# A change to a kernel

A Trainium2 kernel in raw Bass. Each change is traced through the code before it is run; then its result is given, and at the end why.

## The inputs

From the reference program:

~~~python
kernel_name = 'mk_prb_d1_jaxref_r4_6a2564'
_drawn_inputs = setup_inputs
def setup_inputs(seed: int=0):
    np.random.seed(seed)
    _w = jnp.asarray
    def _L0_attn_setup():
        import jax, jax.numpy as jnp
        import numpy as np
        B, T, D = (2, 512, 256)
        H, W = (16, 64)
        HD = D // H
        key = jax.random.key(seed)
        ks = jax.random.split(key, 5)
        s = 0.02
        return {'x': jax.random.normal(ks[0], (B, T, D), dtype=jnp.float32), 'Wqkv': jax.random.normal(ks[1], (3 * D, D), dtype=jnp.float32) * s, 'bqkv': jax.random.normal(ks[2], (3 * D,), dtype=jnp.float32) * s, 'Wo': jax.random.normal(ks[3], (D, D), dtype=jnp.float32) * s, 'bo': jax.random.normal(ks[4], (D,), dtype=jnp.float32) * s}
    _L0_attn_in = _L0_attn_setup()
    def _L0_ffn_setup():
        import jax, jax.numpy as jnp
        import numpy as np
        DIM = 256
        HIDDEN = 768
        SCALE = 1.0 / 127.0
        def _dequant(w_int, dtype):
            return w_int.astype(dtype) * jnp.asarray(SCALE, dtype)
        key = jax.random.key(seed)
        k_x, k_g, k_u, k_d = jax.random.split(key, 4)
        x = jax.random.normal(k_x, (4, 512, DIM), dtype=jnp.float32)
        w_gate = jax.random.randint(k_g, (HIDDEN, DIM), -127, 128, dtype=jnp.int32)
        w_up = jax.random.randint(k_u, (HIDDEN, DIM), -127, 128, dtype=jnp.int32)
        w_down = jax.random.randint(k_d, (DIM, HIDDEN), -127, 128, dtype=jnp.int32)
        return {'x': x, 'w_gate': w_gate, 'w_up': w_up, 'w_down': w_down}
    _L0_ffn_in = _L0_ffn_setup()
    _d = {'L0_attn_x': _L0_attn_in['x'], 'L0_attn_Wqkv': _L0_attn_in['Wqkv'], 'L0_attn_bqkv': _L0_attn_in['bqkv'], 'L0_attn_Wo': _L0_attn_in['Wo'], 'L0_attn_bo': _L0_attn_in['bo'], 'L0_ffn_w_gate': _L0_ffn_in['w_gate'], 'L0_ffn_w_up': _L0_ffn_in['w_up'], 'L0_ffn_w_down': _L0_ffn_in['w_down']}
    _x0 = _d['L0_attn_x']
    _d['L0_attn_x'] = jax.random.normal(jax.random.fold_in(jax.random.key(seed), 1), (1, 4096, 256), dtype=_x0.dtype)
    del _x0
    return _d
def setup_inputs(seed=0):
    import zlib
    import numpy as np
    out = dict(_drawn_inputs(seed))
    spreads = {}
    factors = {'L0_attn_Wqkv': 64.0, 'L0_attn_bqkv': 64.0, 'L0_attn_Wo': 64.0, 'L0_attn_bo': 64.0}
    for name, (base, spread) in spreads.items():
        noise = np.random.default_rng([zlib.crc32(name.encode()), seed]).standard_normal(out[name].shape)
        drawn = base * np.exp(spread * noise) if base else spread * noise
        out[name] = jnp.asarray(drawn.astype(out[name].dtype))
    for name, factor in factors.items():
        out[name] = (out[name] * factor).astype(out[name].dtype)
    return out
~~~

## The kernel

This version passes the check below. Parts that the changes do not touch are left out, as marked.

~~~python
from contextlib import ExitStack
import numpy as np
import concourse.bass as bass
from concourse import mybir
ALU = mybir.AluOpType
ACT = mybir.ActivationFunctionType
AX = mybir.AxisListType
F32 = mybir.dt.float32
F32R = mybir.dt.float32r
BF16 = mybir.dt.bfloat16
I32 = mybir.dt.int32
P = 128
T, D, HID = 4096, 256, 768
H, HD, W = 16, 16, 64
CH = 256
NC = T // CH
TPC = CH // P
KT = D // P
HT = HID // P
NQ = 4
QH = H // NQ
ROWS = 6 * HD + 1
VALID = 6 * HD
AUG = 112
SELR = W + 3 * H
NEG = -1.0e38
EPS = 1e-5
QSCALE = 1.0 / float(np.sqrt(HD))
WSCALE = 1.0 / 127.0
VW = HD + 1
PRODUCTS = ((0, 0), (0, 1), (1, 0), (1, 1), (0, 2), (2, 0))
WQKV, WO, WG = 0, KT * 6, KT * 6 + KT * 2
WU = WG + KT * HT
WD = WU + KT * HT
NBLK = WD + HT * 2
def head_of(g):
    return 8 * (g % 2) + g // 2
def window_mask():
    r, s = np.arange(W)[:, None], np.arange(2 * W)[None, :]
    outside = ((s < W) & (s <= r)) | ((s >= W) & (s - W > r))
    return np.where(outside, NEG, 0.0).astype(np.float32)
def shape_constants():
# ... lines 43 to 52 left out
    return {
# ... lines 54 to 56 left out
        "mask4": np.tile(mask[:, None, :], (1, QH, 1)).astype(bf),
        "sel": sel.astype(bf),
        "left": left.astype(bf),
    }
def layer_program(nc, x, Wqkv, bqkv, Wo, bo, w_gate, w_up, w_down,
                  ident, identb, pair, mask4, sel, left, out):
    x_c = x.rearrange("a (c j p) d -> (a c) p j d", p=P, j=TPC)
    out_c = out.rearrange("a (c j p) d -> (a c) p j d", p=P, j=TPC)
    bq_cols = bqkv.rearrange("(m p) -> p m", p=P)
    bv_row = bqkv[2 * D:3 * D].rearrange("(a n) -> a n", a=1)
    bo_row = bo.rearrange("(a n) -> a n", a=1)
    scratch = nc.dram_tensor("qk_parts_dram", (2, 2, P, 3, 2, CH), BF16, kind="Internal").ap()
    with ExitStack() as ctx:
        def sb(name, shape, dt):
            return ctx.enter_context(nc.sbuf_tensor(name, shape, dt))
        def sem(name):
            return ctx.enter_context(nc.semaphore(name))
        def bank(name, dt=F32, n=512):
            return ctx.enter_context(nc.psum_tensor(name, [P, n], dt))
        ps_s = [bank(f"ps_s{i}") for i in range(2)]
        ps_t = [bank(f"ps_t{i}") for i in range(2)]
        ps_y = [bank(f"ps_y{i}") for i in range(2)]
        ps_d = [bank(f"ps_d{i}") for i in range(2)]
        identity = sb("identity", [P, P], F32)
        identity_b = sb("identity_b", [P, P], BF16)
        pair_eye = sb("pair_eye", [W, P], BF16)
        mask_quad = sb("mask_quad", [W, QH * P], BF16)
        mask_sel = sb("mask_sel", [SELR, H, P], BF16)
        minus_half = sb("minus_half", [P, TPC], F32)
        eps = sb("eps", [P, TPC], F32)
        one = sb("one", [P, H], F32)
        minus_one = sb("minus_one", [P, H], F32)
        bqk = sb("bqk", [P, 6], F32)
        bq_scaled = sb("bq_scaled", [P, 2], F32)
        bv = sb("bv", [P, D], F32)
        bo_rows = sb("bo_rows", [P, D], F32)
        w_hi = sb("w_hi", [P, NBLK, P], F32R)
        w_lo = sb("w_lo", [P, NBLK, P], F32R)
        raw_qkv = sb("raw_qkv", [P, 6, D], F32)
        raw_o = sb("raw_o", [P, 2, D], F32)
        raw_i = sb("raw_i", [P, 3, HT * D], I32)
        raw_f = raw_i[:].bitcast(F32)
# ... lines 99 to 110 left out
        qk_parts = sb("qk_parts", [P, 2, 3, 2 * CH], BF16)
        v_f = sb("v_f", [P, TPC * D], F32)
        v_win = sb("v_win", [P, 2, TPC, 2, 2, H, VW], BF16)
        q_aug = [sb(f"q_aug{i}", [AUG, H // 2, 2, CH], BF16) for i in range(2)]
        k_aug = [sb(f"k_aug{i}", [AUG, H // 2, 2, W + CH], BF16) for i in range(2)]
# ... lines 116 to 131 left out
        out_rows = sb("out_rows", [P, 2, TPC * D], F32)
        rest_sum = sb("rest_sum", [P, 1], F32)
        rest_squares = raw_f[:, 1:3].rearrange("p a n -> p (a n)").bitcast(BF16)[:, 0:(NBLK - WG) * P]
        ones_col = sb("ones_col", [P, 1], F32)
        rest_total = sb("rest_total", [1, 1], F32)
        first_fills = [(one[:], 1.0), (minus_one[:], -1.0), (eps[:], EPS), (minus_half[:], -0.5), (ones_col[:], 1.0)]
        dve_fills = [(k_aug[b][VALID:AUG], 0.0) for b in range(2)] + [(q_aug[b][VALID:ROWS], 1.0) for b in range(2)]
        dve_fills += [(k_aug[0][0:VALID, :, :, 0:W], 0.0), (k_aug[0][VALID:ROWS, :, :, 0:W], NEG)]
        NAUG = len(dve_fills)
        fills = [(v_win[W:P, 1, 1, :, 1, :, 0:HD], 0.0)]
        fills += [(v_win[:, b, j, part, :, :, HD:VW], (1.0, 0.0)[part]) for part in range(2) for b in range(2) for j in range(TPC)]
        NSET = len(first_fills) + len(fills)
        s_ident = sem("s_ident")
        s_const = sem("s_const")
        s_raw = [sem(f"s_raw{i}") for i in range(5)]
        s_set = sem("s_set")
        s_augset = sem("s_augset")
        s_bq = sem("s_bq")
        s_int = sem("s_int")
        s_wT = sem("s_wT")
        s_whi = sem("s_whi")
        s_wlo = sem("s_wlo")
        s_rest = sem("s_rest")
        s_restps = sem("s_restps")
        s_xin = [sem(f"s_xin{i}") for i in range(2)]
        s_stats = sem("s_stats")
# ... lines 158 to 166 left out
        s_qkhi = sem("s_qkhi")
        s_qkr = sem("s_qkr")
# ... lines 169 to 172 left out
        s_vlo = sem("s_vlo")
        s_store = [sem(f"s_store{i}") for i in range(2)]
        s_qaug = sem("s_qaug")
        s_kaug = sem("s_kaug")
# ... lines 177 to 195 left out
        s_yT = sem("s_yT")
        s_yhi = sem("s_yhi")
        s_ylo = sem("s_ylo")
        s_out = sem("s_out")
        s_res = sem("s_res")
        s_done = [sem(f"s_done{i}") for i in range(2)]
        NCONST = 8
        QA, KA, VA = 16 * 6, 16 * 13, 16 * 3
        def wait(eng, s, count):
            if not isinstance(count, int) or count > 0:
                eng.wait_ge(s, count)
        def value(eng, count):
            if isinstance(count, int):
                return count
            register = eng.alloc_register(f"count{nc.next_id()}")
            eng.reg_mov(register, count)
            return eng.snap(register, min_val=0)
        def sweep(eng, step):
            step(0, 0)
            step(1, 1)
            with eng.Fori(1, NC // 2 - 1) as i:
                step(2 * i, 0)
                step(2 * i + 1, 1)
            step(NC - 2, 0)
            step(NC - 1, 1)
        def is_last(c, n=1):
            return isinstance(c, int) and c >= NC - n
        def is_first(c):
            return isinstance(c, int) and c == 0
        def hidden_bank(m):
            return 0 if m == 2 else 1
        def slot_ahead(c, b, k):
            n = k + NQ + 1
            tile = TPC * c + n // NQ
            j = n // NQ
            if isinstance(c, int) and tile >= TPC * NC:
                return None
            return tile, j % TPC, (b if j < TPC else 1 - b), n % NQ
        max_cols_T = ps_s[1][:].bitcast(BF16)[0:SELR, 0:P]
        block = ctx.enter_context(nc.Block())
        @block.sync
        def _(sp):
            sp.dma_start(x_in[:, 0], x_c[0]).then_inc(s_xin[0], 16)
            sp.dma_start(identity[:], ident).then_inc(s_ident, 16)
            sp.dma_start(raw_qkv[:], Wqkv.rearrange("(o p) d -> p o d", p=P)).then_inc(s_raw[0], 16)
            sp.dma_start(x_in[:, 1], x_c[1]).then_inc(s_xin[1], 16)
            with nc.allow_non_contiguous_dma(reason="biases, once"):
                sp.dma_start(bqk[:], bq_cols).then_inc(s_const, 16)
            sp.dma_start(bv[:], bv_row.partition_broadcast(P)).then_inc(s_const, 16)
            sp.dma_start(bo_rows[:], bo_row.partition_broadcast(P)).then_inc(s_const, 16)
            sp.dma_start(identity_b[:], identb).then_inc(s_const, 16)
            sp.dma_start(pair_eye[:], pair).then_inc(s_const, 16)
            sp.dma_start(mask_quad[:].rearrange("r (h s) -> r h s", h=QH), mask4).then_inc(s_const, 16)
            sp.dma_start(mask_sel[:], sel).then_inc(s_const, 16)
            sp.dma_start(max_cols[:, 0:W], left).then_inc(s_const, 16)
            sp.dma_start(raw_o[:], Wo.rearrange("(o p) d -> p o d", p=P)).then_inc(s_raw[1], 16)
            for n, w in enumerate((w_gate, w_up, w_down)):
                sp.dma_start(raw_i[:, n].rearrange("p (o d) -> p o d", d=w.shape[1]),
                             w.rearrange("(o p) d -> p o d", p=P)).then_inc(s_raw[2 + n], 16)
            def lay_out_v(c, b):
                prev = 1 - b
                c1, t1, vw = value(sp, c + 1), value(sp, 8 * (c - 1)), value(sp, VA * c)
                wait(sp, s_pv, t1)
                sp.wait_ge(s_vhi, c1)
                sp.wait_ge(s_vlo, c1)
                wait(sp, s_vwin, vw)
                sp.dma_start(v_win[W:P, b, :, :, 0], v_win[0:W, b, :, :, 1]).then_inc(s_vwin, 16)
                sp.dma_start(v_win[0:W, b, 1, :, 0], v_win[W:P, b, 0, :, 1]).then_inc(s_vwin, 16)
                sp.dma_start(v_win[0:W, b, 0, :, 0], v_win[W:P, prev, 1, :, 1]).then_inc(s_vwin, 16)
            def store_parts(c, b, which):
                split, aug = value(sp, 2 * c + which + 1), value(sp, (QA * c, KA * c - 16)[which])
                sp.wait_ge(s_qkmid, split)
                sp.wait_ge(s_qklo, split)
                wait(sp, (s_qaug, s_kaug)[which], aug)
                sp.dma_start(scratch[b, which].rearrange("p a m t -> p (a m t)"),
                             qk_parts[:, which].rearrange("p a n -> p (a n)")).then_inc(s_store[which], 16)
            def lay_out_qk(c, b):
                prev = 1 - b
                t1, st = value(sp, 8 * (c - 1)), value(sp, 16 * (c + 1))
                wait(sp, s_t, t1)
                if isinstance(c, int) and c < 2:
                    sp.wait_ge(s_augset, NAUG)
                if not is_first(c):
                    sp.dma_start(k_aug[b][:, :, :, 0:W], k_aug[prev][:, :, :, CH:CH + W]).then_inc(s_kaug, 16)
                for which in range(2):
                    sp.wait_ge(s_store[which], st)
                    for n, parts in enumerate(PRODUCTS):
                        rows = slice(HD * n, HD * n + HD)
                        src = scratch[b, which, :, parts[which]].rearrange("(h d) m t -> d h m t", d=HD)
                        if which == 0:
                            sp.dma_start(q_aug[b][rows].rearrange("d h m t -> d h (m t)"),
                                         src.rearrange("d h m t -> d h (m t)")).then_inc(s_qaug, 16)
                        else:
                            for m in range(2):
                                sp.dma_start(k_aug[b][rows, :, m, W:W + CH], src[:, :, m]).then_inc(s_kaug, 16)
            def step(c, b):
                c0, c1 = value(sp, c), value(sp, c + 1)
                if not is_last(c, 2):
                    sp.wait_ge(s_xbo, c1)
                    sp.wait_ge(s_xn, c1)
                    sp.dma_start(x_in[:, b], x_c[c + 2]).then_inc(s_xin[b], 16)
                if not is_last(c):
                    store_parts(c + 1, 1 - b, 1)
                    lay_out_qk(c + 1, 1 - b)
                    lay_out_v(c + 1, 1 - b)
                if not is_first(c):
                    sp.wait_ge(s_res, c0)
                    sp.dma_start(out_c[c - 1], out_rows[:, 1 - b].rearrange("p (j d) -> p j d", j=TPC)) \
                        .then_inc(s_done[1 - b], 16)
                if not is_last(c, 2):
                    store_parts(c + 2, b, 0)
# ... lines 307 to 318 left out
        def _(pe):
            def dense(dst, stat_hi, stat_lo, mov_hi, mov_lo, first, last):
                pairs = [(stat_hi, mov_hi), (stat_lo, mov_hi), (stat_hi, mov_lo)]
                pairs = [(a, m) for a, m in pairs if a is not None and m is not None]
# ... lines 323 to 336 left out
            def transpose_weights(n):
                for i in range(4):
                    src, come = blocks[4 * n + i]
                    if come < 2:
                        pe.wait_ge(s_raw[come], 16)
                    else:
                        pe.wait_ge(s_int, come - 1)
                    mm = pe.transpose(ps_d[n % 2][:, i * P:(i + 1) * P], src, identity[:])
                mm.then_inc(s_wT, 1)
            def transpose_x(c):
                pe.wait_ge(s_xn, c + 1)
                for k in range(KT):
                    for j in range(TPC):
                        mm = pe.transpose(ps_d[1][:, k * CH + j * P:k * CH + (j + 1) * P],
                                          xn[:, j, k * P:(k + 1) * P], identity[:])
                mm.then_inc(s_xT, 1)
            def project(c, b, q_or_k, bank=0):
                for m in range(2):
                    for k in range(KT):
                        blk = WQKV + k * 6 + 2 * q_or_k + m
                        mm = dense(ps_d[bank][:, m * CH:(m + 1) * CH], w_hi[:, blk], w_lo[:, blk],
                                   xT_hi[:, b, k], xT_lo[:, b, k], k == 0, k == KT - 1)
                mm.then_inc(s_proj, 1)
            def project_v(c, b):
                for j in range(TPC):
                    for k in range(KT):
                        blk = WQKV + k * 6 + 4
                        tok = slice(j * P, (j + 1) * P)
                        mm = dense(ps_d[0][:, j * D:(j + 1) * D], xT_hi[:, b, k, tok], xT_lo[:, b, k, tok],
                                   w_hi[:, blk:blk + 2].rearrange("p a n -> p (a n)"),
                                   w_lo[:, blk:blk + 2].rearrange("p a n -> p (a n)"), k == 0, k == KT - 1)
                mm.then_inc(s_proj, 1)
            def transpose_y(c):
                pe.wait_ge(s_y, 4 * (c + 1))
                for k in range(KT):
                    for j in range(TPC):
                        mm = pe.transpose(ps_d[0][:, k * CH + j * P:k * CH + (j + 1) * P],
                                          y[:, j, k * P:(k + 1) * P], identity[:])
                mm.then_inc(s_yT, 1)
            def output(c, b, j, exact):
                dst = ps_d[0][:, j * D:(j + 1) * D]
# ... lines 378 to 413 left out
            def transpose_max(t):
                pe.wait_ge(s_nm, 5 * (t + 1))
                pe.transpose(max_cols_T, max_cols[:], identity_b[:]).then_inc(s_mT, 1)
# ... lines 417 to 502 left out
            def step(c, b, exact):
                for k in range(TPC * NQ):
                    j, u = k // NQ, k % NQ
                    t = TPC * c + j
                    ahead = slot_ahead(c, b, k)
                    if u == 0:
                        pe.wait_ge(s_mrow, t + 1)
                    if ahead is not None:
                        if k == NQ - 1:
                            pe.wait_ge(s_qaug, QA * (c + 2))
                            pe.wait_ge(s_kaug, KA * (c + 2) - 16)
                        scores_by_query(*ahead)
                    scores_by_key(t, j, b, u)
                    if u == NQ - 1 and not (is_last(c) and j == 1):
                        transpose_max(t + 1)
                    fillers(c, b, k, exact)
                    if k == 1:
                        pe.wait_ge(s_vwin, VA * (c + 1))
                    if k > 0:
                        before = k - 1
                        weighted_v(TPC * c + before // NQ, before // NQ, b, before % NQ)
                    elif not is_first(c):
                        weighted_v(t - 1, 1, 1 - b, NQ - 1)
# ... lines 526 to 538 left out
                    output(NC - 1, 1, j, exact)
            pe.wait_ge(s_ident, 16)
            for n in range(3):
                if n == 2:
                    pe.wait_ge(s_wlo, 1)
                transpose_weights(n)
            pe.wait_ge(s_wlo, 2)
            transpose_x(0)
            pe.wait_ge(s_xhi, 1)
            pe.wait_ge(s_xlo, 1)
            pe.wait_ge(s_wlo, 3)
            project(0, 0, 0)
            project(0, 0, 1, bank=1)
# ... lines 552 to 562 left out
            for n in range(4, NBLK // 4):
# ... lines 564 to 568 left out
                transpose_weights(n)
            pe.wait_ge(s_const, 16 * NCONST)
            pe.wait_ge(s_qaug, QA)
            pe.wait_ge(s_kaug, KA - 16)
            pe.wait_ge(s_augset, NAUG)
            for u in range(NQ):
                scores_by_query(0, 0, 0, u)
            scores_by_query(1, 1, 0, 0)
            pe.wait_ge(s_wlo, NBLK // 4)
            pe.wait_ge(s_set, len(first_fills))
            pe.wait_ge(s_rest, 1)
            pe.matmul(ps_t[0][0:1, 0:1], rest_sum[:], ones_col[:], start=True, stop=True).then_inc(s_restps, 1)
            transpose_max(0)
            pe.wait_ge(s_rest, 2)
# ... lines 583 to 589 left out
        def _(act):
            def f32(ap):
                return ap.bitcast(F32)
            def normalise(c, b):
                act.wait_ge(s_ln, 4 * (c + 1))
                wait(act, s_xT, c)
                for j in range(TPC):
                    ins = act.activation(xn[:, j], x_in[:, b, j], ACT.Identity, scale=rstd[:, j:j + 1], bias=shift[:, j:j + 1])
                ins.then_inc(s_xn, 1)
            def x_high(c, b):
                act.wait_ge(s_xT, c + 1)
                wait(act, s_gu, HT * (c - 1))
                act.activation(xT_hi[:, b].rearrange("p k t -> p (k t)"), ps_d[1][:], ACT.Copy).then_inc(s_xhi, 1)
            def qk_out(c, which, bank=0):
                act.wait_ge(s_proj, 3 * c + which + 1)
                wait(act, s_qklo, 2 * (c - 1) + which + 1)
                for m in range(2):
                    bias = bq_scaled[:, m:m + 1] if which == 0 else bqk[:, 2 + m:3 + m]
                    act.activation(qk_f[:, which, m * CH:(m + 1) * CH], ps_d[bank][:, m * CH:(m + 1) * CH],
                                   ACT.Identity, bias=bias, scale=(QSCALE, 1.0)[which]).then_inc(s_qkf, 1)
            def y_high(c):
                act.wait_ge(s_yT, c + 1)
                wait(act, s_out, c)
                act.activation(yT_hi[:], ps_d[0][:], ACT.Copy).then_inc(s_yhi, 1)
# ... lines 614 to 628 left out
            def h_high(c, b, m):
                act.wait_ge(s_hf, HT * c + m + 1)
                wait(act, s_out, c - 1)
                act.activation(h_hi[:, b, m], h_f[:, m % 2], ACT.Copy).then_inc(s_hhi, 1)
            def max_out(t, j):
                act.wait_ge(s_mT, t + 1)
                wait(act, s_t, NQ * (t - 1))
                act.activation(max_rows[:, j], max_cols_T, ACT.Copy).then_inc(s_mrow, 1)
            def step(c, b):
                nb = 1 - b
                for k in range(TPC * NQ):
                    j, u = k // NQ, k % NQ
                    t = TPC * c + j
                    if k < 4:
                        for m in ((1,), (2, 3), (4,), (5,))[k]:
                            h_high(c, b, m)
                    elif k == 6 and not is_last(c):
                        h_high(c + 1, nb, 0)
                    exponentials(t, u)
                    if u == NQ - 1 and not (is_last(c) and j == 1):
                        max_out(t + 1, 1 - j)
                    if k == 4 and not is_last(c, 2):
                        x_high(c + 2, b)
                    if k == 2 and not is_first(c):
                        y_high(c - 1)
                    p_high(t, u)
                    if k == 0:
                        gate_tanh(c, 2)
                        gate_tanh(c, 3)
                    elif k == 1:
                        gate_tanh(c, 4)
                    elif k == 2:
                        gate_tanh(c, 5)
                    elif k == 3 and not is_last(c, 2):
                        normalise(c + 2, b)
                    elif k == 5:
                        if not is_last(c, 2):
                            qk_out(c + 2, 0)
                        if not is_last(c):
                            gate_tanh(c + 1, 0)
                    elif k == 6 and not is_last(c, 2):
                        qk_out(c + 2, 1)
                    elif k == 7 and not is_last(c):
                        gate_tanh(c + 1, 1)
            def weights_high(n):
                act.wait_ge(s_wT, n + 1)
                act.activation(w_hi[:, 4 * n:4 * n + 4].rearrange("p a n -> p (a n)"), ps_d[n % 2][:],
                               ACT.Copy).then_inc(s_whi, 1)
            normalise(0, 0)
            for n in range(3):
                weights_high(n)
            x_high(0, 0)
            act.wait_ge(s_const, 16 * NCONST)
            act.activation(bq_scaled[:], bqk[:, 0:2], ACT.Copy, scale=QSCALE).then_inc(s_bq, 1)
            act.wait_ge(s_bq, 1)
            qk_out(0, 0)
            qk_out(0, 1, bank=1)
            weights_high(3)
            normalise(1, 1)
            x_high(1, 1)
            qk_out(1, 0)
# ... lines 690 to 702 left out
        def _(dve):
            def f32(ap):
                return ap.bitcast(F32)
            def moments(c, b):
                dve.wait_ge(s_xin[b], 16 * ((c - b) // 2 + 1) if isinstance(c, int) else 8 * (c - b) + 16)
                wait(dve, s_ln, 4 * c)
                for j in range(TPC):
                    ins = dve.bn_stats(stats[:, j], x_in[:, b, j])
                ins.then_inc(s_stats, 1)
            def mean_and_variance(c):
                for j in range(TPC):
                    ins = dve.bn_aggr(meanvar[:, j], stats[:, j])
                ins.then_inc(s_mv, 1)
            def x_low(c, b):
                dve.wait_ge(s_xhi, c + 1)
                dve.tensor_tensor(xT_lo[:, b].rearrange("p k t -> p (k t)"), ps_d[1][:],
                                  f32(xT_hi[:, b].rearrange("p k t -> p (k t)")), ALU.subtract).then_inc(s_xlo, 1)
            def qk_high(c, which):
                dve.wait_ge(s_qkf, 4 * c + 2 * which + 2)
                wait(dve, s_store[which], 16 * c)
                dve.tensor_copy(qk_parts[:, which, 0], qk_f[:, which]).then_inc(s_qkhi, 1)
            def qk_middle(c, which):
                dve.wait_ge(s_qkr, 2 * c + which + 1)
                dve.tensor_copy(qk_parts[:, which, 1], qk_f[:, which]).then_inc(s_qkmid, 1)
            def v_high(c, b):
                dve.wait_ge(s_proj, 3 * c + 3)
                if is_first(c):
                    dve.wait_ge(s_const, 16 * NCONST)
                wait(dve, s_vlo, c)
                dve.tensor_tensor(v_f[:].rearrange("p (j n) -> p j n", j=TPC), ps_d[0][:].rearrange("p (j n) -> p j n", j=TPC),
                                  bv[:].rearrange("p (a n) -> p a n", a=1).to_broadcast([P, TPC, D]), ALU.add).then_inc(s_vf, 1)
                dve.wait_ge(s_vf, c + 1)
                wait(dve, s_pv, 8 * (c - 1))
                wait(dve, s_vwin, VA * c)
                dve.tensor_copy(v_win[:, b, :, 0, 1, :, 0:HD], v_f[:].rearrange("p (j h d) -> p j h d", j=TPC, h=H)).then_inc(s_vhi, 1)
            def y_low(c):
                dve.wait_ge(s_yhi, c + 1)
                dve.tensor_tensor(yT_lo[:], ps_d[0][:], f32(yT_hi[:]), ALU.subtract).then_inc(s_ylo, 1)
            def residual(c, b):
                dve.wait_ge(s_out, c + 1)
                dve.wait_ge(s_xbo, c + 1)
                wait(dve, s_done[b], 16 * ((c - b) // 2) if isinstance(c, int) else 8 * (c - b))
                dve.tensor_tensor(out_rows[:, b], ps_d[0][:], x_bo[:, b].rearrange("p j d -> p (j d)"), ALU.add).then_inc(s_res, 1)
            def maxima(t, j, u):
                n = NQ * t + u
                dve.wait_ge(s_s, n + 1)
                if u == 0:
                    wait(dve, s_nm, 5 * (t - 1))
                dve.tensor_reduce(row_max[:, j, QH * u:QH * u + QH], ps_s[u % 2][:].rearrange("p (h s) -> p h s", h=QH),
                                  AX.X, ALU.max).then_inc(s_max, 1)
            def p_low(t, u):
                n = NQ * t + u
                dve.wait_ge(s_phi, n + 1)
                dve.tensor_tensor(p_lo[:, u % 2], p_f[:, u % 2], p_hi[:, u % 2], ALU.subtract).then_inc(s_plo, 1)
            def hidden(c, m):
                dve.wait_ge(s_tanh, HT * c + m + 1)
                src = ps_d[hidden_bank(m)]
                dve.scalar_tensor_tensor(tanh_g[:, m % 2], tanh_g[:, m % 2], 1.0, src[:, 0:CH], ALU.add, ALU.mult).then_inc(s_gt, 1)
                dve.wait_ge(s_gt, HT * c + m + 1)
                wait(dve, s_hhi, HT * c + m - 1)
                dve.scalar_tensor_tensor(h_f[:, m % 2], tanh_g[:, m % 2], 0.5 * WSCALE ** 3, src[:, CH:2 * CH],
                                         ALU.mult, ALU.mult).then_inc(s_hf, 1)
            def h_low(c, b, m):
                dve.wait_ge(s_hhi, HT * c + m + 1)
                dve.tensor_tensor(h_lo[:, b, m], h_f[:, m % 2], f32(h_hi[:, b, m]), ALU.subtract).then_inc(s_hlo, 1)
            def normalise_y(c, t, j, n8):
                dve.wait_ge(s_pv, NQ * t + 2 * n8 + 2)
                if n8 == 0 and j == 0:
                    wait(dve, s_yT, c)
                v = ps_y[n8][:, 0:8 * 2 * VW].rearrange("p (h m a v) -> p h m a v", h=4, m=2, a=2)
                for half in range(2):
                    rows = slice(half * W, (half + 1) * W)
                    ins = dve.reciprocal(recip[rows, n8].rearrange("p (h m) -> p h m", m=2), v[rows, :, :, half, HD])
                ins.then_inc(s_rec, 1)
                dve.wait_ge(s_rec, 2 * t + n8 + 1)
                for half in range(2):
                    rows = slice(half * W, (half + 1) * W)
                    dst = y[rows, j].rearrange("p (m h d) -> p h m d", m=2, h=8)[:, 4 * n8:4 * n8 + 4]
                    r = recip[rows, n8].rearrange("p (h m a) -> p h m a", m=2, a=1).to_broadcast([W, 4, 2, HD])
                    ins = dve.tensor_tensor(dst, v[rows, :, :, half, 0:HD], r, ALU.mult)
                ins.then_inc(s_y, 1)
            def step(c, b):
                nb = 1 - b
                for k in range(TPC * NQ):
                    j, u = k // NQ, k % NQ
                    t = TPC * c + j
                    ahead = slot_ahead(c, b, k)
                    if ahead is not None:
                        maxima(ahead[0], ahead[1], ahead[3])
                    if k == 0 and not is_last(c):
                        if not is_first(c):
                            qk_middle(c + 1, 1)
                    if k == 1 and not is_first(c):
                        normalise_y(c - 1, t - 1, 1, 1)
                    elif k in (3, 7):
                        normalise_y(c, t, j, 0)
                    elif k == 5:
                        normalise_y(c, t - 1, 0, 1)
                    if k < 4:
                        for m in ((1,), (2, 3), (4,), (5,))[k]:
                            h_low(c, b, m)
                    elif k == 6 and not is_last(c):
                        h_low(c + 1, nb, 0)
                    if k == 7 and not is_last(c, 2):
                        qk_middle(c + 2, 0)
                        qk_high(c + 2, 1)
                    if k == 6 and not is_last(c, 2):
                        qk_high(c + 2, 0)
                    p_low(t, u)
                    if k == 0:
                        hidden(c, 2)
                        hidden(c, 3)
                    elif k == 1:
                        if not is_last(c):
                            v_high(c + 1, nb)
                        hidden(c, 4)
                        if not is_last(c, 2):
                            moments(c + 2, b)
                    elif k == 2:
                        if not is_first(c):
                            y_low(c - 1)
                        if not is_last(c, 2):
                            dve.wait_ge(s_stats, c + 3)
                        hidden(c, 5)
                        if not is_last(c, 2):
                            mean_and_variance(c + 2)
                    elif k == 4:
                        if not is_last(c, 2):
                            x_low(c + 2, b)
                        if not is_first(c):
                            residual(c - 1, nb)
                    elif k == 5 and not is_last(c):
                        hidden(c + 1, 0)
                    elif k == 7 and not is_last(c):
                        hidden(c + 1, 1)
            def weights_low(n):
                dve.wait_ge(s_whi, n + 1)
                span = slice(4 * n, 4 * n + 4)
                dve.tensor_tensor(w_lo[:, span].rearrange("p a n -> p (a n)"), ps_d[n % 2][:],
                                  f32(w_hi[:, span].rearrange("p a n -> p (a n)")), ALU.subtract).then_inc(s_wlo, 1)
            for tile, first_value in dve_fills[0:4]:
                dve.memset(tile, first_value).then_inc(s_augset, 1)
            dve.wait_ge(s_augset, 4)
            for tile, first_value in dve_fills[4:]:
                dve.memset(tile, first_value).then_inc(s_augset, 1)
            moments(0, 0)
            dve.wait_ge(s_stats, 1)
            mean_and_variance(0)
            for n in range(2):
                weights_low(n)
            weights_low(2)
            x_low(0, 0)
            qk_high(0, 0)
            qk_high(0, 1)
            dve.wait_ge(s_set, NSET)
            v_high(0, 0)
            qk_middle(0, 0)
            qk_middle(0, 1)
            moments(1, 1)
            dve.wait_ge(s_stats, 2)
            weights_low(3)
            mean_and_variance(1)
            for n in range(3):
                dve.wait_ge(s_raw[2 + n], 16)
                dve.tensor_copy(raw_f[:, n], raw_i[:, n]).then_inc(s_int, 1)
            x_low(1, 1)
            for which in range(2):
                qk_high(1, which)
            for which in range(2):
                qk_middle(1, which)
            for n in range(4, NBLK // 4):
                weights_low(n)
            for u in range(NQ):
                maxima(0, 0, u)
            maxima(1, 1, 0)
            dve.wait_ge(s_restps, 1)
            dve.tensor_copy(rest_total[:], ps_t[0][0:1, 0:1]).then_inc(s_rest, 1)
            hidden(0, 0)
            h_low(0, 0, 0)
# ... lines 882 to 887 left out
        def _(pool):
            def scale_and_shift(c, b):
                pool.wait_ge(s_mv, c + 1)
                wait(pool, s_xn, c)
                pool.tensor_tensor(var_eps[:], meanvar[:, :, 1], eps[:], ALU.add).then_inc(s_ln, 1)
                pool.tensor_tensor(neg_mean[:], meanvar[:, :, 0], minus_one[:, 0:TPC], ALU.mult).then_inc(s_ln, 1)
                pool.wait_ge(s_ln, 4 * c + 2)
                pool.tensor_tensor(rstd[:], var_eps[:], minus_half[:], ALU.pow).then_inc(s_ln, 1)
                pool.wait_ge(s_ln, 4 * c + 3)
                pool.tensor_tensor(shift[:], neg_mean[:], rstd[:], ALU.mult).then_inc(s_ln, 1)
            def split_qk(c, which):
                pool.wait_ge(s_qkhi, 2 * c + which + 1)
                pool.tensor_tensor(qk_f[:, which], qk_f[:, which], qk_parts[:, which, 0], ALU.subtract).then_inc(s_qkr, 1)
                pool.wait_ge(s_qkmid, 2 * c + which + 1)
                pool.tensor_tensor(qk_parts[:, which, 2], qk_f[:, which], qk_parts[:, which, 1], ALU.subtract).then_inc(s_qklo, 1)
            def v_low(c, b):
                pool.wait_ge(s_vhi, c + 1)
                pool.tensor_tensor(v_win[:, b, :, 1, 1, :, 0:HD], v_f[:].rearrange("p (j h d) -> p j h d", j=TPC, h=H),
                                   v_win[:, b, :, 0, 1, :, 0:HD], ALU.subtract).then_inc(s_vlo, 1)
            def add_bo(c, b):
                pool.wait_ge(s_xin[b], 16 * ((c - b) // 2 + 1) if isinstance(c, int) else 8 * (c - b) + 16)
                wait(pool, s_res, c - 1)
                pool.tensor_tensor(x_bo[:, b], x_in[:, b],
                                   bo_rows[:].rearrange("p (a n) -> p a n", a=1).to_broadcast([P, TPC, D]), ALU.add).then_inc(s_xbo, 1)
            def max_parts(t, j):
                base = 5 * t
                pool.wait_ge(s_max, NQ * (t + 1))
                wait(pool, s_mT, t)
                parts = [max_cols[:, W + H * n:W + H * (n + 1)] for n in range(3)]
                pool.tensor_tensor(neg_max[:], row_max[:, j], minus_one[:], ALU.mult).then_inc(s_nm, 1)
                pool.tensor_tensor(parts[0], row_max[:, j], minus_one[:], ALU.mult).then_inc(s_nm, 1)
                pool.wait_ge(s_nm, base + 2)
                pool.tensor_tensor(neg_max_rest[:], neg_max[:], parts[0], ALU.subtract).then_inc(s_nm, 1)
                pool.wait_ge(s_nm, base + 3)
                pool.tensor_tensor(parts[1], neg_max_rest[:], one[:], ALU.mult).then_inc(s_nm, 1)
                pool.wait_ge(s_nm, base + 4)
                pool.tensor_tensor(parts[2], neg_max_rest[:], parts[1], ALU.subtract).then_inc(s_nm, 1)
            def step(c, b):
                if not is_last(c):
                    v_low(c + 1, 1 - b)
                max_parts(TPC * c + 1, 1)
                if not is_last(c, 2):
                    scale_and_shift(c + 2, b)
                if not is_last(c):
                    add_bo(c + 1, 1 - b)
                if not is_last(c, 2):
                    split_qk(c + 2, 0)
                if not is_last(c):
                    max_parts(TPC * c + 2, 0)
                if not is_last(c, 2):
                    split_qk(c + 2, 1)
            def fill(n, tile, first_value):
                wait(pool, s_set, n)
                pool.memset(tile, first_value).then_inc(s_set, 1)
            for n, (tile, first_value) in enumerate(first_fills):
                fill(n, tile, first_value)
            pool.wait_ge(s_set, len(first_fills))
            scale_and_shift(0, 0)
            pool.wait_ge(s_ln, 4)
            for n, (tile, first_value) in enumerate(fills):
                fill(len(first_fills) + n, tile, first_value)
            pool.wait_ge(s_set, NSET)
            split_qk(0, 0)
            split_qk(0, 1)
            v_low(0, 0)
            scale_and_shift(1, 1)
            pool.wait_ge(s_const, 16 * NCONST)
            add_bo(0, 0)
            split_qk(1, 0)
            split_qk(1, 1)
            max_parts(0, 0)
            sweep(pool, step)
_INS = ["L0_attn_x", "L0_attn_Wqkv", "L0_attn_bqkv", "L0_attn_Wo", "L0_attn_bo",
        "L0_ffn_w_gate", "L0_ffn_w_up", "L0_ffn_w_down"]
def kernel(**inputs):
    import concourse.bacc as bacc
# ... lines 964 to 967 left out
    for name, a in named.items():
        arrays[f"in_{name}"] = a
        args.append(nc.dram_tensor(f"in_{name}", a.shape, mybir.dt.from_np(a.dtype), kind="ExternalInput").ap())
    out = nc.dram_tensor("out_rows_dram", (1, T, D), F32, kind="ExternalOutput").ap()
# ... lines 972 to 975 left out
~~~

## The check

Each version is built for the chip and then run in the instruction-level simulator with its race detector on. The run must end, and the outputs must be finite and agree with the reference within bounds. A version can fail by a data race, a semaphore race, a deadlock, NaN or inf, wrong values, a read of memory that it has not written, or a refusal by the build. The simulator fills memory that was never written with NaN and refuses most reads of bytes that still belong to an earlier tile.

## Change 1, to the kernel above

~~~diff
--- before.py
+++ after.py
@@ -28,7 +28,8 @@
 QSCALE = 1.0 / float(np.sqrt(HD))
 WSCALE = 1.0 / 127.0
 VW = HD + 1
-PRODUCTS = ((0, 0), (0, 1), (1, 0), (1, 1), (0, 2), (2, 0))
+PRODUCTS = ((0, 0), (0, 1), (0, 2), (1, 0), (1, 1), (2, 0))
+GROUPS = ((0, 3, 0), (3, 2, 1), (5, 1, 2))
 WQKV, WO, WG = 0, KT * 6, KT * 6 + KT * 2
 WU = WG + KT * HT
 WD = WU + KT * HT
@@ -62,10 +63,10 @@
                   ident, identb, pair, mask4, sel, left, out):
     x_c = x.rearrange("a (c j p) d -> (a c) p j d", p=P, j=TPC)
     out_c = out.rearrange("a (c j p) d -> (a c) p j d", p=P, j=TPC)
-    bq_cols = bqkv.rearrange("(m p) -> p m", p=P)
+    bqk_rows = bqkv[0:2 * D].rearrange("(m p) -> m p", p=P)
     bv_row = bqkv[2 * D:3 * D].rearrange("(a n) -> a n", a=1)
     bo_row = bo.rearrange("(a n) -> a n", a=1)
-    scratch = nc.dram_tensor("qk_parts_dram", (2, 2, P, 3, 2, CH), BF16, kind="Internal").ap()
+    scratch = nc.dram_tensor("qk_parts_dram", (2, 2, 3, P, 2 * CH), BF16, kind="Internal").ap()
     with ExitStack() as ctx:
         def sb(name, shape, dt):
             return ctx.enter_context(nc.sbuf_tensor(name, shape, dt))
@@ -86,7 +87,9 @@
         eps = sb("eps", [P, TPC], F32)
         one = sb("one", [P, H], F32)
         minus_one = sb("minus_one", [P, H], F32)
-        bqk = sb("bqk", [P, 6], F32)
+        bqk_in = sb("bqk_in", [4, P], F32)
+        bqk_rows_dh = sb("bqk_rows_dh", [4, P], F32)
+        bqk = sb("bqk", [P, 4], F32)
         bq_scaled = sb("bq_scaled", [P, 2], F32)
         bv = sb("bv", [P, D], F32)
         bo_rows = sb("bo_rows", [P, D], F32)
@@ -135,9 +138,13 @@
         ones_col = sb("ones_col", [P, 1], F32)
         rest_total = sb("rest_total", [1, 1], F32)
         first_fills = [(one[:], 1.0), (minus_one[:], -1.0), (eps[:], EPS), (minus_half[:], -0.5), (ones_col[:], 1.0)]
-        dve_fills = [(k_aug[b][VALID:AUG], 0.0) for b in range(2)] + [(q_aug[b][VALID:ROWS], 1.0) for b in range(2)]
-        dve_fills += [(k_aug[0][0:VALID, :, :, 0:W], 0.0), (k_aug[0][VALID:ROWS, :, :, 0:W], NEG)]
-        NAUG = len(dve_fills)
+        def pairs(ap):
+            return ap.bitcast(F32)
+        two_ones = float(np.array([1.0, 1.0], np.dtype("bfloat16")).view(np.float32)[0])
+        aug_fills = [(pairs(k_aug[b][VALID:AUG]), 0.0) for b in range(2)]
+        aug_fills += [(pairs(q_aug[b][VALID:ROWS]), two_ones) for b in range(2)]
+        aug_fills += [(pairs(k_aug[0][0:VALID, :, :, 0:W]), 0.0), (k_aug[0][VALID:ROWS, :, :, 0:W], NEG)]
+        NAUG = len(aug_fills)
         fills = [(v_win[W:P, 1, 1, :, 1, :, 0:HD], 0.0)]
         fills += [(v_win[:, b, j, part, :, :, HD:VW], (1.0, 0.0)[part]) for part in range(2) for b in range(2) for j in range(TPC)]
         NSET = len(first_fills) + len(fills)
@@ -146,6 +153,9 @@
         s_raw = [sem(f"s_raw{i}") for i in range(5)]
         s_set = sem("s_set")
         s_augset = sem("s_augset")
+        s_bqin = sem("s_bqin")
+        s_bqr = sem("s_bqr")
+        s_bqT = sem("s_bqT")
         s_bq = sem("s_bq")
         s_int = sem("s_int")
         s_wT = sem("s_wT")
@@ -199,8 +209,8 @@
         s_out = sem("s_out")
         s_res = sem("s_res")
         s_done = [sem(f"s_done{i}") for i in range(2)]
-        NCONST = 8
-        QA, KA, VA = 16 * 6, 16 * 13, 16 * 3
+        NCONST = 7
+        QA, KA, VA = 16 * 3, 16 * 4, 16 * 3
         def wait(eng, s, count):
             if not isinstance(count, int) or count > 0:
                 eng.wait_ge(s, count)
@@ -239,8 +249,7 @@
             sp.dma_start(identity[:], ident).then_inc(s_ident, 16)
             sp.dma_start(raw_qkv[:], Wqkv.rearrange("(o p) d -> p o d", p=P)).then_inc(s_raw[0], 16)
             sp.dma_start(x_in[:, 1], x_c[1]).then_inc(s_xin[1], 16)
-            with nc.allow_non_contiguous_dma(reason="biases, once"):
-                sp.dma_start(bqk[:], bq_cols).then_inc(s_const, 16)
+            sp.dma_start(bqk_in[:], bqk_rows).then_inc(s_bqin, 16)
             sp.dma_start(bv[:], bv_row.partition_broadcast(P)).then_inc(s_const, 16)
             sp.dma_start(bo_rows[:], bo_row.partition_broadcast(P)).then_inc(s_const, 16)
             sp.dma_start(identity_b[:], identb).then_inc(s_const, 16)
@@ -267,8 +276,7 @@
                 sp.wait_ge(s_qkmid, split)
                 sp.wait_ge(s_qklo, split)
                 wait(sp, (s_qaug, s_kaug)[which], aug)
-                sp.dma_start(scratch[b, which].rearrange("p a m t -> p (a m t)"),
-                             qk_parts[:, which].rearrange("p a n -> p (a n)")).then_inc(s_store[which], 16)
+                sp.dma_start(scratch[b, which].rearrange("a p n -> p a n"), qk_parts[:, which]).then_inc(s_store[which], 16)
             def lay_out_qk(c, b):
                 prev = 1 - b
                 t1, st = value(sp, 8 * (c - 1)), value(sp, 16 * (c + 1))
@@ -279,15 +287,14 @@
                     sp.dma_start(k_aug[b][:, :, :, 0:W], k_aug[prev][:, :, :, CH:CH + W]).then_inc(s_kaug, 16)
                 for which in range(2):
                     sp.wait_ge(s_store[which], st)
-                    for n, parts in enumerate(PRODUCTS):
-                        rows = slice(HD * n, HD * n + HD)
-                        src = scratch[b, which, :, parts[which]].rearrange("(h d) m t -> d h m t", d=HD)
+                    for first, many, q_part in GROUPS:
+                        rows = slice(HD * first, HD * (first + many))
                         if which == 0:
-                            sp.dma_start(q_aug[b][rows].rearrange("d h m t -> d h (m t)"),
-                                         src.rearrange("d h m t -> d h (m t)")).then_inc(s_qaug, 16)
+                            src = scratch[b, 0, q_part].rearrange("(a d h) n -> a d (h n)", a=1, d=HD).to_broadcast([many, HD, 8 * 2 * CH])
+                            sp.dma_start(q_aug[b][rows].rearrange("r h m t -> r (h m t)"), src).then_inc(s_qaug, 16)
                         else:
-                            for m in range(2):
-                                sp.dma_start(k_aug[b][rows, :, m, W:W + CH], src[:, :, m]).then_inc(s_kaug, 16)
+                            src = scratch[b, 1, 0:many].rearrange("a (d h) (m t) -> (a d) (h m) t", d=HD, m=2)
+                            sp.dma_start(k_aug[b][rows, :, :, W:W + CH].rearrange("r h m t -> r (h m) t"), src).then_inc(s_kaug, 16)
             def step(c, b):
                 c0, c1 = value(sp, c), value(sp, c + 1)
                 if not is_last(c, 2):
@@ -341,7 +348,11 @@
                         pe.wait_ge(s_raw[come], 16)
                     else:
                         pe.wait_ge(s_int, come - 1)
-                    mm = pe.transpose(ps_d[n % 2][:, i * P:(i + 1) * P], src, identity[:])
+                    dst = ps_d[n % 2][:, i * P:(i + 1) * P]
+                    if 4 * n + i < 6 * KT and (4 * n + i) % 6 < 4:
+                        dst = dst.rearrange("p (d h) -> p h d", d=HD)
+                        src = src.rearrange("p (a n) -> p a n", a=1)
+                    mm = pe.transpose(dst, src, identity[:])
                 mm.then_inc(s_wT, 1)
             def transpose_x(c):
                 pe.wait_ge(s_xn, c + 1)
@@ -542,6 +553,8 @@
                 if n == 2:
                     pe.wait_ge(s_wlo, 1)
                 transpose_weights(n)
+            pe.wait_ge(s_bqr, 1)
+            pe.transpose(ps_t[1][:, 0:4], bqk_rows_dh[:], identity[0:4, 0:4]).then_inc(s_bqT, 1)
             pe.wait_ge(s_wlo, 2)
             transpose_x(0)
             pe.wait_ge(s_xhi, 1)
@@ -675,12 +688,16 @@
                 act.activation(w_hi[:, 4 * n:4 * n + 4].rearrange("p a n -> p (a n)"), ps_d[n % 2][:],
                                ACT.Copy).then_inc(s_whi, 1)
             normalise(0, 0)
+            act.wait_ge(s_bqin, 16)
+            act.activation(bqk_rows_dh[:].rearrange("m (d h) -> m d h", d=HD), bqk_in[:].rearrange("m (h d) -> m d h", d=HD),
+                           ACT.Copy).then_inc(s_bqr, 1)
             for n in range(3):
                 weights_high(n)
             x_high(0, 0)
-            act.wait_ge(s_const, 16 * NCONST)
-            act.activation(bq_scaled[:], bqk[:, 0:2], ACT.Copy, scale=QSCALE).then_inc(s_bq, 1)
-            act.wait_ge(s_bq, 1)
+            act.wait_ge(s_bqT, 1)
+            act.activation(bqk[:], ps_t[1][:, 0:4], ACT.Copy).then_inc(s_bq, 1)
+            act.activation(bq_scaled[:], ps_t[1][:, 0:2], ACT.Copy, scale=QSCALE).then_inc(s_bq, 1)
+            act.wait_ge(s_bq, 2)
             qk_out(0, 0)
             qk_out(0, 1, bank=1)
             weights_high(3)
@@ -789,9 +806,6 @@
                     ahead = slot_ahead(c, b, k)
                     if ahead is not None:
                         maxima(ahead[0], ahead[1], ahead[3])
-                    if k == 0 and not is_last(c):
-                        if not is_first(c):
-                            qk_middle(c + 1, 1)
                     if k == 1 and not is_first(c):
                         normalise_y(c - 1, t - 1, 1, 1)
                     elif k in (3, 7):
@@ -803,11 +817,10 @@
                             h_low(c, b, m)
                     elif k == 6 and not is_last(c):
                         h_low(c + 1, nb, 0)
-                    if k == 7 and not is_last(c, 2):
+                    if k == 6 and not is_last(c, 2):
                         qk_middle(c + 2, 0)
+                    elif k == 7 and not is_last(c, 2):
                         qk_high(c + 2, 1)
-                    if k == 6 and not is_last(c, 2):
-                        qk_high(c + 2, 0)
                     p_low(t, u)
                     if k == 0:
                         hidden(c, 2)
@@ -831,45 +844,45 @@
                             x_low(c + 2, b)
                         if not is_first(c):
                             residual(c - 1, nb)
-                    elif k == 5 and not is_last(c):
-                        hidden(c + 1, 0)
-                    elif k == 7 and not is_last(c):
-                        hidden(c + 1, 1)
+                    elif k == 5:
+                        if not is_last(c, 2):
+                            qk_high(c + 2, 0)
+                        if not is_last(c):
+                            hidden(c + 1, 0)
+                    elif k == 7:
+                        if not is_last(c, 2):
+                            qk_middle(c + 2, 1)
+                        if not is_last(c):
+                            hidden(c + 1, 1)
             def weights_low(n):
                 dve.wait_ge(s_whi, n + 1)
                 span = slice(4 * n, 4 * n + 4)
                 dve.tensor_tensor(w_lo[:, span].rearrange("p a n -> p (a n)"), ps_d[n % 2][:],
                                   f32(w_hi[:, span].rearrange("p a n -> p (a n)")), ALU.subtract).then_inc(s_wlo, 1)
-            for tile, first_value in dve_fills[0:4]:
-                dve.memset(tile, first_value).then_inc(s_augset, 1)
-            dve.wait_ge(s_augset, 4)
-            for tile, first_value in dve_fills[4:]:
-                dve.memset(tile, first_value).then_inc(s_augset, 1)
             moments(0, 0)
             dve.wait_ge(s_stats, 1)
             mean_and_variance(0)
-            for n in range(2):
+            for n in range(3):
                 weights_low(n)
-            weights_low(2)
             x_low(0, 0)
             qk_high(0, 0)
+            moments(1, 1)
             qk_high(0, 1)
+            qk_middle(0, 0)
+            dve.wait_ge(s_stats, 2)
+            qk_middle(0, 1)
+            mean_and_variance(1)
+            weights_low(3)
             dve.wait_ge(s_set, NSET)
             v_high(0, 0)
-            qk_middle(0, 0)
-            qk_middle(0, 1)
-            moments(1, 1)
-            dve.wait_ge(s_stats, 2)
-            weights_low(3)
-            mean_and_variance(1)
-            for n in range(3):
-                dve.wait_ge(s_raw[2 + n], 16)
-                dve.tensor_copy(raw_f[:, n], raw_i[:, n]).then_inc(s_int, 1)
             x_low(1, 1)
             for which in range(2):
                 qk_high(1, which)
             for which in range(2):
                 qk_middle(1, which)
+            for n in range(3):
+                dve.wait_ge(s_raw[2 + n], 16)
+                dve.tensor_copy(raw_f[:, n], raw_i[:, n]).then_inc(s_int, 1)
             for n in range(4, NBLK // 4):
                 weights_low(n)
             for u in range(NQ):
@@ -895,9 +908,10 @@
                 pool.tensor_tensor(rstd[:], var_eps[:], minus_half[:], ALU.pow).then_inc(s_ln, 1)
                 pool.wait_ge(s_ln, 4 * c + 3)
                 pool.tensor_tensor(shift[:], neg_mean[:], rstd[:], ALU.mult).then_inc(s_ln, 1)
-            def split_qk(c, which):
+            def qk_rest(c, which):
                 pool.wait_ge(s_qkhi, 2 * c + which + 1)
                 pool.tensor_tensor(qk_f[:, which], qk_f[:, which], qk_parts[:, which, 0], ALU.subtract).then_inc(s_qkr, 1)
+            def qk_low(c, which):
                 pool.wait_ge(s_qkmid, 2 * c + which + 1)
                 pool.tensor_tensor(qk_parts[:, which, 2], qk_f[:, which], qk_parts[:, which, 1], ALU.subtract).then_inc(s_qklo, 1)
             def v_low(c, b):
@@ -931,11 +945,13 @@
                 if not is_last(c):
                     add_bo(c + 1, 1 - b)
                 if not is_last(c, 2):
-                    split_qk(c + 2, 0)
+                    qk_rest(c + 2, 0)
                 if not is_last(c):
                     max_parts(TPC * c + 2, 0)
                 if not is_last(c, 2):
-                    split_qk(c + 2, 1)
+                    qk_low(c + 2, 0)
+                    qk_rest(c + 2, 1)
+                    qk_low(c + 2, 1)
             def fill(n, tile, first_value):
                 wait(pool, s_set, n)
                 pool.memset(tile, first_value).then_inc(s_set, 1)
@@ -947,14 +963,27 @@
             for n, (tile, first_value) in enumerate(fills):
                 fill(len(first_fills) + n, tile, first_value)
             pool.wait_ge(s_set, NSET)
-            split_qk(0, 0)
-            split_qk(0, 1)
+            for n, (tile, first_value) in enumerate(aug_fills[0:4]):
+                wait(pool, s_augset, n)
+                pool.memset(tile, first_value).then_inc(s_augset, 1)
+            pool.wait_ge(s_augset, 4)
+            qk_rest(0, 0)
+            qk_rest(0, 1)
+            qk_low(0, 0)
+            qk_low(0, 1)
+            scale_and_shift(1, 1)
             v_low(0, 0)
-            scale_and_shift(1, 1)
+            pool.wait_ge(s_vlo, 1)
+            for n, (tile, first_value) in enumerate(aug_fills[4:]):
+                pool.wait_ge(s_augset, 4 + n)
+                pool.memset(tile, first_value).then_inc(s_augset, 1)
+            pool.wait_ge(s_augset, NAUG)
+            qk_rest(1, 0)
+            qk_rest(1, 1)
+            qk_low(1, 0)
+            qk_low(1, 1)
             pool.wait_ge(s_const, 16 * NCONST)
             add_bo(0, 0)
-            split_qk(1, 0)
-            split_qk(1, 1)
             max_parts(0, 0)
             sweep(pool, step)
 _INS = ["L0_attn_x", "L0_attn_Wqkv", "L0_attn_bqkv", "L0_attn_Wo", "L0_attn_bo",
~~~

### Trace

1. The hunks, in order.
   - `PRODUCTS` is reordered and `GROUPS` added.
   - `bq_cols` becomes `bqk_rows` [4,128]; `scratch` becomes (2,2,3,P,512).
   - New `bqk_in`, `bqk_rows_dh` [4,P]; `bqk` shrinks to [P,4].
   - `dve_fills` becomes `aug_fills` with float32 views, six entries.
   - New `s_bqin`, `s_bqr`, `s_bqT`; `NCONST` 7, `QA` 48, `KA` 64.
   - The bias DMA moves to `s_bqin`; `store_parts` and `lay_out_qk` use the new scratch layout.
   - `transpose_weights` permutes destination columns for q and k blocks; a bias transpose goes into `ps_t[1]`.
   - ACT permutes the bias and copies it out of `ps_t[1]`.
   - DVE moves `qk_high`, `qk_middle`, `moments(1, 1)`, `weights_low(3)` and the integer casts.
   - Pool splits `split_qk` into `qk_rest` and `qk_low`, and takes over the fills.

2. Product order. Rows 0..2 hold q part 0 with k parts 0,1,2; rows 3,4 hold q part 1 with k parts 0,1; row 5 holds q part 2 with k part 0. `GROUPS` says (first 0, many 3, q 0), (3, 2, 1), (5, 1, 2), and k always takes `0:many`. The same six pairs are summed, and both operands use the same row order.

3. Does the weight permutation match the scratch view? The destination `"p (d h) -> p h d"` walks h then d, so source row h*16+d lands in column d*8+h. The test `(4 * n + i) % 6 < 4` below 12 selects blocks 0-3 and 6-9, which are those that `WQKV + k * 6 + 2 * q_or_k + m` reads for q and k. V blocks 4, 5, 10, 11 stay in order. Projection output partition is then d*8+h. `"(a d h) n -> a d (h n)"` puts row d at stride 8*512 with h inside, giving (d, h, m, t), which is the `q_aug` order. For k, a has stride 128*512 = 65536 and d has 16 steps of 4096 = 65536, so `(a d)` merges; `(h m)` has stride 256 and merges. In `k_aug`, h stride 640 and m stride 320 merge too; both sides are [16*many, 16, 256]. The values agree.

4. The q DMA has source [many,16,4096] with a zero step and destination [16*many,4096]. Element counts are equal: 3*16*4096 = 48*4096. Whether the builder compares counts or shapes is not printed, so some risk of a refusal stays. The repeat is on the source side; the Trainium skill's DMA page allows a source to repeat and faults only repeated destinations. The destination steps partitions in dim 0 alone.

5. Bias path. `bqk_rows_dh[m, d*8+h]` takes `bqk_in[m, h*16+d]`, so it follows the weight order. PE waits `s_bqr` 1, and `s_ident` earlier, then transposes [4,128] against a [4,4] identity into `ps_t[1][:, 0:4]`. ACT waits `s_bqT` 1, makes two copies, then `s_bq` 2 before `qk_out`. Every column read, `2+m` at most 3, fits [P,4]. Could later score writes to `ps_t[1]` pass these reads? PE's scores follow `s_qaug` QA, which follows the store, `s_qklo`, `s_qkhi`, `s_qkf`, and thus ACT after `s_bq` 2. Ordered.

6. Counts. `s_const` has bv, bo_rows, identity_b, pair_eye, mask_quad, mask_sel and left: 7, as `NCONST` says. ACT's dropped `s_const` wait protected only `bqk`. Per chunk q issues 3 DMAs = 48; k issues 3 plus the window copy = 64, and 48 = KA-16 for chunk 0. Chunk 1 totals 112 = 2*64-16. `store_parts` waits `KA * c - 16` before chunk c's layout, so no later DMA can fill an earlier count.

7. Fills on Pool. Is a byte read before its fill? `lay_out_qk` waits `s_augset` 6 for c < 2, and PE waits `NAUG` before scoring. Row 96 of `k_aug[0]` is zeroed by fill 0, then set to `NEG` by fill 5; `pool.wait_ge(s_augset, 4 + n)` separates them. The zero view is 64 bf16 = 32 words per run, with even strides 320 and 640. The pair pattern is 0x3F803F80, an ordinary float32 value, so both halves read 1.0. The moved fill uses memset into SBUF, which the GpSimd page lists. `np.dtype("bfloat16")` needs the type registered; the `bf` definition is in the partly left out `shape_constants`, so this is unseen.

8. Prologue order: is there a cycle? DVE `qk_high(0,0)` gives `s_qkhi` 1; Pool `qk_rest(0,0)` gives `s_qkr` 1. `moments(1,1)` needs `s_ln` 4, given before the fills. `qk_high(0,1)` follows, and `qk_rest(0,1)` gives `s_qkr` 2; both middles proceed, and the two `qk_low` follow. `mean_and_variance(1)` then frees `scale_and_shift(1,1)`. `v_low(0,0)` waits `v_high(0,0)`, which waits `s_set` NSET, given before the first augmented fill. `v_high` waits for no layout DMA, so Pool reaches fills 4 and 5 and SP passes `s_augset`.

9. `weights_low(3)` now precedes `v_high(0,0)`. It needs `s_whi` 4, hence PE's transpose group 3 into `ps_d[1]`, whose prior reader is `qk_out(0, 1, bank=1)`. V's projection sits in `ps_d[0]`. A wait on `s_vf` ahead of group 3 would close a cycle, and those PE lines are left out; the printed bank use requires none. Blocks 12..15 are `Wo`, so group 3 needs no `s_int`. The casts moved after `qk_middle(1,1)`, and `s_int` is first needed in the printed loop from n = 4.

10. Chunk 1 prologue: `qk_high(1,0)` waits `s_store[0]` 16, from chunk 0's store, which depends on step 8 only. Pool's `qk_rest(1,*)` follow fills that depend on nothing further. `add_bo(0,0)` comes later but is awaited by SP only for its x reload and by DVE's residual. No cycle in the visible lines.

11. A middle trip, c = 2. ACT at k = 5 runs `qk_out(4, 0)`, waiting `s_qklo` 7. That comes from Pool's `qk_low(3,0)` in trip 1, after DVE's trip-1 k = 6 middle. DVE k = 5 tail: `qk_high(4,0)`, `s_qkf` 18. Pool reaches `qk_rest(4,0)` after `add_bo(3)`, whose `s_res` 2 is from DVE k = 4. DVE k = 6 first does its maxima, then `qk_middle(4,0)` on `s_qkr` 9. Pool's `max_parts(6, 0)` needs `s_max` 28, which the k = 6 maxima (slot 11) reaches, so it does not block `qk_low(4,0)`.

12. k = 7: `qk_high(4,1)` gives `s_qkhi` 10, `qk_rest(4,1)` gives `s_qkr` 10, then DVE's tail `qk_middle(4,1)`. Between them Pool's `qk_low(4,0)` needs `s_qkmid` 9, already given. `qk_high(4,1)` waits `s_store[1]` 64, from SP's `store_parts(3, 1, 1)` early in step 2, needing `s_qkmid` 8 from the end of trip 1. The removed k = 0 middle is thus covered, and trip 0 uses the prologue's `qk_middle(1,1)`. Trips NC-2 and NC-1 skip every c+2 call.

13. Hazards in the split. `qk_f` is overwritten by `qk_rest` only after `s_qkhi`, and by ACT only after `s_qklo`. `qk_low` reads `qk_f` after `s_qkmid`, which follows `s_qkr`, so the caution that Pool instructions do not fence the Q7 cores is met. `qk_parts` middle writes follow `qk_high`'s store wait on DVE.

14. Weighing. No race or wrong index follows from printed lines. What remains is the 2-D against 3-D DMA shape, the 3-D transpose operands and the unseen PE waits. The riskiest new access is the `ps_t[1]` bias, closed by `act.wait_ge(s_bq, 2)` ahead of `qk_out`. The forecast is a pass, with a build refusal as the main alternative and a deadlock next.

Verdict before the run: it passes the check (chance of passing: 77 in 100).

### Result

The version passed the check.

## Why change 1 passed

A near version failed with a data race:

~~~text
RaceCondition: Serialization hazard (Pool instruction with Q7 core 0 writing SBUF partitions 96-111 then Pool instruction with Q7 core 6 writing SBUF partitions 96-111): the earlier instruction is Pool instruction #27 and engine Pool is only synchronized with Pool instructions through #26 when the current instruction issues; two Q7 cores both reading, or both writing, the same 16 SBUF partitions at the same time can corrupt data and hang the Pool engine (seen on trn2 hardware). Make the Pool engine wait for the earlier instruction's completion before it issues the current one.
Earlier instruction:
[cut]
~~~

From that version to this one:

~~~diff
--- before.py
+++ after.py
@@ -967,4 +967,5 @@
                 wait(pool, s_augset, n)
                 pool.memset(tile, first_value).then_inc(s_augset, 1)
+            pool.wait_ge(s_augset, 4)
             qk_rest(0, 0)
             qk_rest(0, 1)
@@ -973,7 +974,9 @@
             scale_and_shift(1, 1)
             v_low(0, 0)
+            pool.wait_ge(s_vlo, 1)
             for n, (tile, first_value) in enumerate(aug_fills[4:]):
                 pool.wait_ge(s_augset, 4 + n)
                 pool.memset(tile, first_value).then_inc(s_augset, 1)
+            pool.wait_ge(s_augset, NAUG)
             qk_rest(1, 0)
             qk_rest(1, 1)
~~~

The riskiest move puts the augmentation fills on Pool, whose cores nothing synchronises between instructions, as the Trainium skill's GPSIMD page says. The settled fact decides the rest: Q7 cores count from the operand's start partition. A fill of `k_aug[b][VALID:AUG]` or `q_aug[b][VALID:ROWS]` starts at 96, so core 0 has partitions 96-111. `qk_rest`, on all 128 partitions, gives those partitions to core 6. The buffers differ, so no data dependency orders the two, and `s_qkhi` comes from DVE without waiting for any of these fills.

The near version lacked three waits and failed with exactly "Q7 core 0 writing SBUF partitions 96-111 then ... core 6". The message names no buffer. The likely pair is the fourth fill, `q_aug[1][VALID:ROWS]`, which no wait follows there, and `qk_rest(0, 0)`. `pool.wait_ge(s_augset, 4)` now separates them.

Of the other two added waits, the last covers a like place. `pool.wait_ge(s_vlo, 1)` stands between `v_low`'s core 6 and the last `NEG` fill's core 0, but the loop's wait on `4 + n`, for the fill issued after `v_low`, already keeps these two apart. `pool.wait_ge(s_augset, NAUG)` keeps that fill clear of `qk_rest(1, 0)`. Inside each list the waits on `n` and `4 + n` chain the fills. Versions lacking only one of the three: not run. The rule for two cores writing the same partitions is the message's; the simulator pass settles nothing about the chip.

The trace in hindsight. The forecast rested on steps 6, 8, 11 and 12, whose counts recompute: 48 and 64, 7 constants, `s_qklo` 7, `s_qkf` 18, `s_max` 28, `s_store[1]` 64. The risk shown by the near run was not closed. Step 7 tested fills only for order in the same row and before the layout DMAs and PE reads. Step 13 raised the Q7 caution only for `qk_f` and `qk_low`. Neither compared core numbers of fills starting at 96 with operations starting at 0.

The result settles step 4's shape doubt, step 7's `np.dtype("bfloat16")` doubt and step 9's unseen PE waits, as far as build and simulator go. Steps 7 and 9 touched left-out lines.

To carry over. When fills move onto Pool, compare each one's start partition with its Pool neighbours': if different Q7 cores would write the same 16 partitions, look for a completion wait between them, even when the buffers differ.
